# Multi-scale linear attention block with routed expert feed-forward, pipelined over images

A Trainium2 kernel in raw Bass, and a series of changes to it. Each change is traced through the code, then its result is given.

The kernel runs eight images as a software pipeline: step s does the qkv projection of image s except channel tiles 4 and 5, which follow in step s + 1, attention work of image s - 1, the second branch, projection and routing of image s - 2, and the expert feed-forward of image s - 3. `schedule` builds one item list per kind of step, and the tensor, scalar and gpsimd engines walk that list in order, while the vector engine runs a loop over depthwise taps with small tasks at fixed counts. Matrix results pass through the two PSUM banks `wbk`; `bank_filled` and `bank_drained` count fills and drains, and `FIL`, `NF` and `base` turn an item into its count. Feed-forward features go through `hb`, `gh` and `gl` in slots of `GB`, ordered by `g_high`, `g_scaled` and `g_low`, and are summed in `acc`. Most other order comes from counting semaphores such as `taps`, `tap_added`, `rden_made`, `route` and `out_made`, whose targets are computed from the image number.

## The inputs

The reference program's inputs, by name, type and shape:

~~~text
x: float32 [8, 256, 32, 32]
L0_conv_qkv_w: float32 [768, 256, 1, 1]
L0_conv_agg_dw_w: float32 [768, 1, 5, 5]
L0_conv_agg_pw_w: float32 [768, 8, 1, 1]
L0_conv_proj_w: float32 [256, 512, 1, 1]
L0_conv_bn_gamma: float32 [256]
L0_conv_bn_beta: float32 [256]
L0_conv_bn_mean: float32 [256]
L0_conv_bn_var: float32 [256]
L0_ffn_router_w: float32 [11, 256]
L0_ffn_W1: float32 [6, 256, 341]
L0_ffn_b1: float32 [6, 341]
L0_ffn_W2: float32 [6, 341, 256]
L0_ffn_b2: float32 [6, 256]
~~~

## The kernel

This version passes the check below. Parts that the changes do not touch are left out, as marked.

~~~python
import numpy as np
from contextlib import ExitStack
import concourse.bass as bass
from concourse import mybir
F32 = mybir.dt.float32
F16 = mybir.dt.float16
U32 = mybir.dt.uint32
ALU = mybir.AluOpType
ACT = mybir.ActivationFunctionType
AX_X = mybir.AxisListType.X
P = 128
B, C, HH, WW = 8, 256, 32, 32
T = HH * WW
CT = C // P
QKV = 3 * C
QT = QKV // P
DIM = 8
TAPS = 5
E, F = 6, 341
FT = (E * F + P - 1) // P
NP_ = 11
CH = 512
NCH = T // CH
TT = T // P
HG = P // DIM
RD = P + HG
WB = 2
GB = 4
LAG = 3
X_SCALE, W_SCALE, G_SCALE = 256.0, 64.0, 16.0
LN_C_EPS, LN_T_EPS, ATT_EPS, BN_EPS = 1e-6, 1e-5, 1e-15, 1e-5
CENTER = (TAPS // 2) * TAPS + TAPS // 2
LAST_TAP = CENTER + 1
BASE_TAPS = [CENTER + TAPS, CENTER - TAPS, CENTER - 1, CENTER + 2 * TAPS, CENTER - 2 * TAPS, CENTER - 2]
def base_taps(first, m):
    return (0 if m < 2 else len(BASE_TAPS)) if first else 3
def tap_order(first, pair):
    skip = BASE_TAPS[:base_taps(first, 2 * pair)] + [CENTER, LAST_TAP]
    return [CENTER] + [t for t in range(TAPS * TAPS) if t not in skip] + [LAST_TAP, None]
def tap_ops(first, pair):
    return sum(2 * len(tap_order(first, p)) for p in range(pair))
def schedule(a, d, c, f):
    o = []
    todo = list(range(NCH * FT)) if f else []
    def second(n):
        o.append(("second", n))
        if n % FT == FT - 1:
            o.append(("final", n // FT))
    def ffn(k):
        for _ in range(k):
            if todo:
                n = todo.pop(0)
                o.append(("ffn", n))
                if n > 0:
                    o.append(("gsplit", n - 1))
                if n >= LAG:
                    second(n - LAG)
    def with_base(items):
        for item in items:
            o.append(item)
            o.extend(waiting[:at_a_time])
            del waiting[:at_a_time]
    def qkv(m):
        with_base(("qkv", m, ch) for ch in range(NCH))
    def agg(*ms):
        o.extend(("agg", m, ch) for m in ms for ch in range(NCH))
    first = d and not c
    waiting = [("base", 1, m, i) for m in range(2, QT) for i in range(base_taps(first, m))] if d else []
    at_a_time = 6 if first else 1
    def spread_out(items, every):
        for n, item in enumerate(items):
            o.append(item)
            if n % every == every - 1:
                ffn(1)
# ... lines 75 to 113 left out
    if d:
        spread_out([("tok", t) for t in range(2, TT)], 1)
        with_base([("kv", 0, 0), ("kv", 0, 1)])
        o.append(("mask", 0))
    if c:
        o.extend([("stats", 1, 0), ("rnorm", 1)])
    ffn(1)
    if d:
        spread_out([("att", 0, t) for t in range(TT)], 1)
        o.append(("scale", 0))
    if c:
        o.extend([("rbc", 1, ch) for ch in range(NCH)] + [("apply", 1)])
    ffn(2)
    if d:
        o.extend(("back", 0, ch, g) for ch in range(NCH) for g in range(2))
    if c:
        o.extend([("high", 1), ("low", 1)])
    ffn(1)
    if a:
        qkv(0)
    if c:
        o.append(("usum",))
    if a:
        qkv(1)
    if c:
        o.append(("logits",))
    ffn(1)
    o.extend(waiting)
    if d:
        agg(0, 1)
    waiting = [("base", 0, m, i) for m in range(2) for i in range(base_taps(not d, m))] if a else []
    ffn(2)
    if a:
        qkv(2)
    if d:
        with_base(("agg", m, ch) for m in (2, 3) for ch in range(NCH))
    o.extend(waiting)
    if c and not a:
        o.append(("exp",))
    ffn(len(todo))
    if f:
        o.append(("gsplit", NCH * FT - 1))
        second(NCH * FT - LAG)
    for ch in range(NCH):
        if a:
            o.append(("qkv", 3, ch))
        if f:
            second(NCH * FT - LAG + 1 + ch)
    if c and a:
        o.append(("exp",))
    return o
BANKED = ("qkv", "agg", "kv", "stats", "rbc", "att", "back", "proj", "tok", "logits", "ffn")
def fills(order):
    return {it: n for n, it in enumerate([it for it in order if it[0] in BANKED])}
def past(s, k):
    return not isinstance(s, int) or s >= k
def build(nc, x, w_qkv, w_dw, w_pw, w_proj, bn, bn_rows, w_router, w1, b1, w2, b2, parts, out):
    with ExitStack() as ctx:
        def sb(name, shape, dt=F32):
            return ctx.enter_context(nc.sbuf_tensor(name, shape, dt))
        def sem(name):
            return ctx.enter_context(nc.semaphore(name))
# ... lines 176 to 232 left out
        dacc = ctx.enter_context(nc.psum_tensor("dacc", [P, 2, T], F32))
        acc = ctx.enter_context(nc.psum_tensor("acc", [P, CT, CH], F32))
        wbk = [ctx.enter_context(nc.psum_tensor(f"wbk{i}", [P, CH], F32)) for i in range(WB)]
# ... lines 236 to 286 left out
        SEED = 4
        NB = CT * NCH
        ROUTE = 13
        block = ctx.enter_context(nc.Block())
        KINDS = [(1, 0, 0, 0), (1, 1, 0, 0), (1, 1, 1, 0), (1, 1, 1, 1), (0, 1, 1, 1), (0, 0, 1, 1), (0, 0, 0, 1)]
        FULL = KINDS[3]
        ORD = {k: schedule(*k) for k in KINDS}
        FIL = {k: fills(o) for k, o in ORD.items()}
        NF = {k: len(f) for k, f in FIL.items()}
        assert all(n % WB == 0 for n in NF.values()) and B % 2 == 0
        def tail(kind, s, it):
            before = FULL if kind == FULL and past(s, 4) else KINDS[KINDS.index(kind) - 1]
            return NF[before] - (FIL[before][it] + 1)
        def is_first(j):
            return isinstance(j, int) and j == 0
        def taps_done(j, pair):
            if is_first(j):
                return tap_ops(True, pair)
            return j * tap_ops(False, QT // 2) + (tap_ops(True, QT // 2) - tap_ops(False, QT // 2)
                                                  + tap_ops(False, pair))
        def base_done(j, m):
            def before(first, m):
                return sum(base_taps(first, i) for i in range(m))
            if is_first(j):
                return before(True, m)
            return j * before(False, QT) + (before(True, QT) - before(False, QT) + before(False, m))
        def drained_qkv(kind, s, base, d, m):
            if d == 1 and m < 4:
                return base - tail(kind, s, ("qkv", m, NCH - 1))
            return base + (FIL[kind]["qkv", m, NCH - 1] + 1)
        def clip(tap):
            dy, dx = tap // TAPS - TAPS // 2, tap % TAPS - TAPS // 2
            oy, iy, ny = max(0, -dy), max(0, dy), HH - abs(dy)
            ox, ix, nx = max(0, -dx), max(0, dx), WW - abs(dx)
            return (slice(oy, oy + ny), slice(ox, ox + nx)), (slice(iy, iy + ny), slice(ix, ix + nx))
        def run_steps(eng, step, peeled=4):
            base = 0
            for s in range(peeled):
                step(KINDS[min(s, 3)], s, s % 2, base)
                base += NF[KINDS[min(s, 3)]]
            pairs = (B - 4) // 2
            with eng.Fori(0, pairs) as it:
                step(FULL, it * 2 + peeled, peeled % 2, it * (2 * NF[FULL]) + base)
                step(FULL, it * 2 + (peeled + 1), 1 - peeled % 2, it * (2 * NF[FULL]) + (base + NF[FULL]))
            base += 2 * pairs * NF[FULL]
            for s in range(peeled + 2 * pairs, B + 3):
                kind = KINDS[max(3, 4 + s - B)]
                step(kind, s, s % 2, base)
                base += NF[kind]
        @block.sync
        def _(sp):
# ... lines 338 to 357 left out
            def step(kind, s, par, base):
# ... lines 359 to 362 left out
                if kind[3]:
                    jf = s - 3
                    yr = yrs[1 - par]
                    for c in range(NCH):
                        sp.wait_ge(out_made, jf * NB + (SEED + (c + 1) * CT))
                        sp.dma_start(out[bass.ds(jf, 1), :, c * CH:(c + 1) * CH].rearrange("o (k p) n -> p (o k) n", p=P),
                                     yr[:, :, c * CH:(c + 1) * CH]).then_inc(out_stored, 16)
                    if not isinstance(s, int) or s <= B:
                        sp.wait_ge(out_stored, jf * (16 * NCH) + 16 * NCH)
                        sp.dma_start(yr[:], x[bass.ds(s - 1, 1)].rearrange("o (k p) n -> p (o k) n", p=P)
                                     ).then_inc(yr_loaded, 16)
            run_steps(sp, step, peeled=3)
            sp.wait_ge(out_stored, B * NCH * 16)
        @block.tensor
        def _(pe):
            pe.wait_ge(wq_loaded, 16)
            pe.wait_ge(mean_made, 1)
            for dst, lo, hi in ((wbk[0][:, :], 0, CH), (wbk[1][:, 0:QKV - CH], CH, QKV)):
                for k in range(CT):
                    last = nc.tensor.matmul(dst, mean_w[:], wqr[:, k, lo:hi], start=(k == 0), stop=(k == CT - 1))
            last.then_inc(q_means, 1)
            pe.wait_ge(w1_loaded, 32)
            af = dacc[:].rearrange("p a (b n) -> p (a b) n", n=CH)
            for n in range(FT * P // CH):
# ... lines 387 to 391 left out
            last.then_inc(w1_means, 1)
            pe.wait_ge(q_centred, 4)
            pe.wait_ge(consts_made, 1)
            def step(kind, s, par, base):
                j = s - 2
                jf = s - 3
                n = 0
                if kind == KINDS[1]:
                    pe.wait_ge(weights_ready, 1)
                for it in ORD[kind]:
                    what = it[0]
                    if what == "second":
                        second(kind, jf, base, it[1])
                        continue
                    if what not in BANKED:
                        continue
                    if not isinstance(base, int) or base + n - (WB - 1) > 0:
                        pe.wait_ge(bank_drained, base + (n - (WB - 1)))
                    b = wbk[n % WB]
                    n += 1
                    if what == "qkv":
                        m, c = it[1:]
                        if m == 0 and c == 0:
                            pe.wait_ge(low_made[0], s * 2 + 2)
                            if kind == KINDS[0]:
                                pe.wait_ge(q_split, 1)
                        last = split_product(b[:], wqh, wql, xh, xl, m, c)
                    elif what == "agg":
                        m, c = it[1:]
                        if m % 2 == 0 and c == 0:
                            jj = j if m == 4 else s - 1
                            pe.wait_ge(taps, taps_done(jj, m // 2 + 1))
                        if m < 2:
                            last = nc.tensor.matmul(b[:], pw[:, m, :], dwo[:, m, c * CH:(c + 1) * CH],
# ... lines 426 to 431 left out
                    elif what == "tok":
                        t = it[1]
                        if t == 0:
                            pe.wait_ge(bank_drained, base + (FIL[kind]["qkv", 5, NCH - 1] + 1))
                        for i in range(4):
                            last = nc.tensor.transpose(b[:, i * P:(i + 1) * P], qkvs[:, 2 + i, t * P:(t + 1) * P],
                                                       ident[:])
                    elif what == "kv":
                        h, g = it[1:]
                        if g == 0:
                            src = ("agg", 5, NCH - 1) if h else ("tok", TT - 1)
                            pe.wait_ge(bank_drained, base + (FIL[kind][src] + 1))
                        for t in range(TT):
                            last = nc.tensor.matmul(b[:, 0:P + 1], kt[:, t, g, :], vt[:, t, g, 0:P + 1],
                                                    start=(t == 0), stop=(t == TT - 1))
                    elif what == "att":
                        h, t = it[1:]
                        if t == 0:
                            pe.wait_ge(kvm_made[h], (s - 1 - h) * 4 + 4)
                            if h == 0:
                                pe.wait_ge(q_relued, s * 2)
                        for g in range(2):
                            last = nc.tensor.matmul(b[:, g * RD:(g + 1) * RD], qr[:, g, t * P:(t + 1) * P],
                                                    kvm[:, g, :], start=True, stop=True)
                    elif what == "back":
                        h, c, g = it[1:]
                        if g == 0:
                            pe.wait_ge(att_scaled[h], (s - 1 - h) * 2 + (c + 1))
                        for i in range(CH // P):
                            last = nc.tensor.transpose(b[:, i * P:(i + 1) * P], kt[:, c * (CH // P) + i, g, :],
                                                       ident[:])
                    elif what == "proj":
                        c, m = it[1:]
                        if c == 0 and m == 0:
                            pe.wait_ge(bank_drained, base + (FIL[kind]["back", 1, NCH - 1, 1] + 1))
                        for k in range(2 * CT):
                            last = nc.tensor.matmul(b[:], wp[:, k, m * P:(m + 1) * P],
                                                    (ac, qr)[k // CT][:, k % CT, c * CH:(c + 1) * CH],
                                                    start=(k == 0), stop=(k == 2 * CT - 1))
                    elif what == "stats":
# ... lines 472 to 474 left out
                        for q in src:
                            pe.wait_ge(summed[L], jj * 2 + (q + 1))
                            data = rb[:, :] if q == 0 else nrm[:, 0, :]
                            for t in range(TT):
                                last = nc.tensor.matmul(b[:, q * TT + t:q * TT + t + 1], data[:, t * P:(t + 1) * P],
                                                        mean_w[:, 0:1], start=True, stop=True)
                    elif what == "rbc":
                        L, c = it[1:]
                        if c == 0:
                            pe.wait_ge(diag_made[L], (s if L == 0 else j) + 1)
                        last = nc.tensor.matmul(b[:], spread[:], rb[:, c * CH:(c + 1) * CH], start=True, stop=True)
                    elif what == "logits":
                        pe.wait_ge(u_made, j * 2 + 2)
                        for k in range(CT):
                            last = nc.tensor.matmul(b[:, 0:NP_], us[:, k:k + 1].to_broadcast([P, P]), rws[:, k, :],
                                                    start=(k == 0), stop=(k == CT - 1))
                    elif what == "ffn":
                        f = it[1]
                        c, t = f // FT, f % FT
                        if f == 0:
                            pe.wait_ge(low_made[1], jf * 2 + 2)
                        last = split_product(b[:], w1h, w1l, ths[1 - par], tls[1 - par], t, c)
                    last.then_inc(bank_filled, 1)
            def split_product(dst, wh, wl, dh, dl, m, c):
                parts = [(w, d, k) for w, d in ((wh, dh), (wh, dl), (wl, dh)) for k in range(CT)]
                for i, (w, d, k) in enumerate(parts):
                    last = nc.tensor.matmul(dst, w[:, k, m * P:(m + 1) * P], d[:, k, c * CH:(c + 1) * CH],
                                            start=(i == 0), stop=(i == len(parts) - 1))
                return last
            def second(kind, jf, base, f):
                c, t = f // FT, f % FT
                pe.wait_ge(g_low, jf * (NCH * FT) + (f + 1))
                if t == 0:
                    pe.wait_ge(acc_drained, jf * NB + (SEED + c * CT))
                for m in range(CT):
                    for i, (w, d) in enumerate(((w2h, gh), (w2h, gl), (w2l, gh))):
                        last = nc.tensor.matmul(acc[:, m, :], w[:, t, m * P:(m + 1) * P], d[:, f % GB, :],
                                                start=(t == 0 and i == 0), stop=(t == FT - 1 and i == 2),
                                                skip_group_check=True)
                if t == FT - 1:
                    last.then_inc(summed_up, 1)
            run_steps(pe, step)
        @block.scalar
        def _(act):
            act.wait_ge(consts_made, 1)
            act.sem_inc(acc_drained, SEED)
            def step(kind, s, par, base):
# ... lines 522 to 525 left out
                if kind == KINDS[1]:
                    act.wait_ge(weights_ready, 1)
                for it in ORD[kind]:
                    what = it[0]
                    if what == "weights":
                        if it[1] == 0:
                            act.wait_ge(q_centred, 4)
                            nc.scalar.activation(wqh[:], wqr, ACT.Copy, scale=W_SCALE).then_inc(q_high, 1)
                            act.wait_ge(setup_dve, 2)
                            nc.scalar.activation(bnr[:, 1, :], bnr[:, 1, :], ACT.Sqrt).then_inc(bn_root, 1)
                            nc.scalar.activation(bnc[:, 3, :], bnc[:, 3, :], ACT.Sqrt).then_inc(bn_root, 1)
                        else:
                            act.wait_ge(w1_centred, 4)
                            nc.scalar.activation(w1h[:], w1r, ACT.Copy, scale=W_SCALE).then_inc(w_high, 1)
                            act.wait_ge(w2_loaded, 32)
                            for i in range(2):
                                nc.scalar.activation(w2h[:, i * (FT // 2):(i + 1) * (FT // 2)], w2r[i], ACT.Copy,
                                                     scale=W_SCALE).then_inc(w_high, 1)
                        continue
                    if what == "base":
# ... lines 546 to 550 left out
                        if i == 0:
                            act.wait_ge(bank_drained, drained_qkv(kind, s, base, d, m))
                            (oy, ox), (iy, ix) = clip(BASE_TAPS[0])
                            d3 = dwo[:, m, :].rearrange("p (y x) -> p y x", x=WW)
                            ins = nc.scalar.activation(d3[:, oy, :], x3[:, iy, :], ACT.Copy, scale=w)
                        else:
                            if not (is_first(jj) and done == 0 and i == 1):
                                act.wait_ge(tap_added, done + (i - 1))
                            ins = nc.scalar.activation(tapb[:, i % 2, :], qkvs[:, m, :], ACT.Copy, scale=w)
                        ins.then_inc(tap_scaled, 1)
                        continue
                    if what == "high":
                        L = it[1]
                        for m in range(CT):
                            act.wait_ge(normed[L], (j if L else s) * 2 + (m + 1))
                            nc.scalar.activation((ths[par] if L else xh)[:, m, :], nrm[:, m, :], ACT.Copy
                                                 ).then_inc(high_made[L], 1)
                        continue
                    if what == "gsplit":
                        f = it[1]
                        if f == 0:
                            act.wait_ge(route, jf * ROUTE + ROUTE)
                        act.wait_ge(bank_drained, base + (FIL[kind]["ffn", f] + 1))
                        w = ewg[1 - par][:, f % FT:f % FT + 1]
                        nc.scalar.activation(gh[:, f % GB, :], hb[:, f % GB, :], ACT.Copy, scale=w).then_inc(g_high, 1)
                        continue
                    if what == "squares":
                        L = it[1]
                        if L == 0:
                            act.wait_ge(x_loaded, s * 16 + 16)
                        for m in range(CT):
                            if L == 1:
                                act.wait_ge(y_made, j * NB + NB)
                            elif past(s, 3):
                                act.wait_ge(low_made[1], s * 2 - 4)
                            nc.scalar.activation(nrm[:, m, :], (xa, yr)[L][:, m, :], ACT.Square).then_inc(squared[L], 1)
                        continue
# ... lines 588 to 591 left out
                    if what == "usum":
                        for m in range(CT):
                            act.wait_ge(normed[1], j * 2 + 2)
                            if m:
                                act.wait_ge(u_made, j * 2 + m)
                            nc.scalar.activation(rb[:, :], nrm[:, m, :], ACT.Copy, scale=1.0 / (T * X_SCALE),
                                                 accum_out=us[:, m:m + 1]).then_inc(u_made, 1)
                        continue
                    if what == "exp":
                        act.wait_ge(max_made, j + 1)
                        nc.scalar.activation(ex[:, 0:NP_], lg[:, 0:NP_], ACT.Exp, bias=rt[:, 0:1],
                                             accum_out=rt[:, 1:2]).then_inc(exp_made, 1)
                        nc.scalar.activation(rt[:, 2:4], mx[:, 0:2], ACT.Exp, bias=rt[:, 0:1]).then_inc(exp_made, 1)
                        continue
                    if what == "final":
                        c = it[1]
                        act.wait_ge(summed_up, jf * NCH + (c + 1))
                        for m in range(CT):
                            if c == 0 and kind[2]:
                                act.wait_ge(y_made, j * NB + NB)
                            act.wait_ge(out_made, jf * NB + (SEED + c * CT + m - 1))
                            nc.scalar.activation(sum_b[:, m, :], acc[:, m, :], ACT.Identity,
                                                 scale=1.0 / (W_SCALE * G_SCALE),
                                                 bias=obs[1 - par][:, m:m + 1]).then_inc(acc_drained, 1)
                        continue
                    if what not in BANKED:
                        continue
                    act.wait_ge(bank_filled, base + (n + 1))
                    b = wbk[n % WB]
                    n += 1
                    if what == "qkv":
                        m, c = it[1:]
                        if c == 0 and m % 2 == 0:
                            if m == 4 and past(s, 2):
                                act.wait_ge(taps, taps_done(j, 3))
                            if m < 4 and past(s, 1):
                                act.wait_ge(taps, taps_done(s - 1, m // 2 + 1))
                            if m == 0 and past(s, 1):
                                act.wait_ge(q_relued, s * 2)
                        last = nc.scalar.activation(qkvs[:, m, c * CH:(c + 1) * CH], b[:], ACT.Copy,
                                                    scale=1.0 / (X_SCALE * W_SCALE))
# ... lines 633 to 653 left out
                        last = nc.scalar.activation(den[:, t, :, :], bt[:, :, P:RD], ACT.Copy, bias=ATT_EPS)
                    elif what == "back":
                        h, c, g = it[1:]
                        last = nc.scalar.activation((ac, qr)[h][:, g, c * CH:(c + 1) * CH], b[:], ACT.Copy)
                    elif what == "proj":
                        c, m = it[1:]
                        if c > 0:
                            act.wait_ge(y_made, j * NB + (c * CT + m - 1))
                        elif kind[3]:
                            act.wait_ge(out_made, jf * NB + SEED)
                        last = nc.scalar.activation(sum_b[:, m, :], b[:], ACT.Identity, bias=pbias[:, m:m + 1])
                    elif what == "stats":
                        L, i = it[1:]
                        if L == 0:
                            last = nc.scalar.activation(st[0][:, i, :], b[:, i * TT:(i + 1) * TT], ACT.Copy)
                        else:
                            last = nc.scalar.activation(st[1][:].rearrange("p a b -> p (a b)"), b[:, 0:2 * TT], ACT.Copy)
                    elif what == "rbc":
                        L, c = it[1:]
# ... lines 673 to 675 left out
                    elif what == "ffn":
                        f = it[1]
                        last = nc.scalar.activation(hb[:, f % GB, :], b[:], ACT.Gelu, bias=b1s[:, f % FT:f % FT + 1],
                                                    scale=1.0 / (X_SCALE * W_SCALE))
                    last.then_inc(bank_drained, 1)
            run_steps(act, step)
        @block.gpsimd
        def _(pool):
            chain = [0]
            def after(ins):
                chain[0] += 1
                ins.then_inc(setup_pool, 1)
                pool.wait_ge(setup_pool, chain[0])
            nc.gpsimd.memset(mean_w[:], 1.0 / C).then_inc(mean_made, 1)
            after(nc.gpsimd.memset(ident[:], 0.0))
# ... lines 691 to 706 left out
            def norm_sums(L, s, jj, src):
                if L == 0:
                    pool.wait_ge(x_loaded, jj * 16 + 16)
                else:
                    pool.wait_ge(y_made, jj * NB + NB)
                if past(s, 3):
                    pool.wait_ge(u_made, s * 2 - 4)
                nc.gpsimd.tensor_tensor(rb[:, :], src[:, 0, :], src[:, 1, :], ALU.add).then_inc(summed[L], 1)
                pool.wait_ge(squared[L], jj * 2 + 2)
                nc.gpsimd.tensor_tensor(nrm[:, 0, :], nrm[:, 0, :], nrm[:, 1, :], ALU.add).then_inc(summed[L], 1)
# ... lines 717 to 733 left out
            def norm_apply(L, src, kind, base):
                pool.wait_ge(bank_drained, base + (FIL[kind]["rbc", L, NCH - 1] + 1))
                for m in range(CT):
                    nc.gpsimd.tensor_tensor(nrm[:, m, :], src[:, m, :], rb[:, :], ALU.mult).then_inc(normed[L], 1)
            def mask_kv(h, kind, base):
                pool.wait_ge(bank_drained, base + (FIL[kind]["kv", h, 1] + 1))
                pool.sem_inc(pool_gate, 1)
                for g in range(2):
                    nc.gpsimd.tensor_tensor(kvm[:, g, 0:P], kvr[:, g, 0:P], blk[:], ALU.mult).then_inc(kvm_made[h], 1)
                    nc.gpsimd.tensor_scalar(kvm[:, g, P:RD], hm[:], kvr[:, g, P:P + 1], 0.0, ALU.mult, ALU.add
                                            ).then_inc(kvm_made[h], 1)
            def scale_att(h, jj):
                for c in range(NCH):
                    pool.wait_ge(rden_made[h], jj * 2 + (c + 1))
                    tl = slice(c * (CH // P), (c + 1) * (CH // P))
                    v = kt[:, tl].rearrange("p t g (h i) -> p (t g h) i", i=DIM)
                    r = den[:, tl].rearrange("p t g h -> p (t g h)").unsqueeze(2).to_broadcast([P, CH // P * 2 * HG, DIM])
                    nc.gpsimd.tensor_tensor(v, v, r, ALU.mult).then_inc(att_scaled[h], 1)
            def lows(L, jj, high, low):
                for m in range(CT):
                    pool.wait_ge(high_made[L], jj * 2 + (m + 1))
                    nc.gpsimd.tensor_tensor(low[:, m, :], nrm[:, m, :], high[:, m, :], ALU.subtract
                                            ).then_inc(low_made[L], 1)
            def step(kind, s, par, base):
                j = s - 2
                jf = s - 3
                for it in ORD[kind]:
# ... lines 761 to 763 left out
                    elif what == "base":
                        d, m, i = it[1:]
                        done = base_done(s - d, m)
                        pool.wait_ge(tap_scaled, done + (i + 1))
                        d3 = dwo[:, m, :].rearrange("p (y x) -> p y x", x=WW)
                        if i == 0:
                            pool.sem_inc(pool_gate, 1)
                            ins = nc.gpsimd.memset(d3[:, HH - 1:HH, :], 0.0)
                        else:
                            pool.wait_ge(tap_added, done + i)
                            (oy, ox), (iy, ix) = clip(BASE_TAPS[i])
                            t3 = tapb[:, i % 2, :].rearrange("p (y x) -> p y x", x=WW)
                            ins = nc.gpsimd.tensor_tensor(d3[:, oy, ox], d3[:, oy, ox], t3[:, iy, ix], ALU.add)
                        ins.then_inc(tap_added, 1)
                    elif what == "low":
                        L = it[1]
# ... lines 780 to 782 left out
                    elif what == "apply":
                        L = it[1]
# ... lines 785 to 789 left out
                    elif what == "proj":
                        c, m = it[1:]
                        if c == 0 and m == 0:
                            pool.wait_ge(yr_loaded, j * 16 + 16)
                        pool.wait_ge(bank_drained, base + (FIL[kind][it] + 1))
                        v = yrs[par][:, m, c * CH:(c + 1) * CH]
                        nc.gpsimd.tensor_tensor(v, v, sum_b[:, m, :], ALU.add).then_inc(y_made, 1)
                    elif what == "final":
                        c = it[1]
                        for m in range(CT):
                            pool.wait_ge(acc_drained, jf * NB + (SEED + c * CT + m + 1))
                            v = yrs[1 - par][:, m, c * CH:(c + 1) * CH]
                            nc.gpsimd.tensor_tensor(v, v, sum_b[:, m, :], ALU.add).then_inc(out_made, 1)
                    elif what == "gsplit":
                        f = it[1]
                        pool.wait_ge(g_high, jf * (NCH * FT) + (f + 1))
                        pool.sem_inc(pool_gate, 1)
                        nc.gpsimd.tensor_scalar(hb[:, f % GB, :], hb[:, f % GB, :], ewg[1 - par][:, f % FT:f % FT + 1],
                                                0.0, ALU.mult, ALU.add).then_inc(g_scaled, 1)
                        pool.wait_ge(g_scaled, jf * (NCH * FT) + (f + 1))
                        nc.gpsimd.tensor_tensor(gl[:, f % GB, :], hb[:, f % GB, :], gh[:, f % GB, :], ALU.subtract
                                                ).then_inc(g_low, 1)
            run_steps(pool, step)
        @block.vector
        def _(dve):
            dve.wait_ge(q_means, 1)
            for k in range(CT):
                nc.vector.tensor_tensor(wqr[:, k, 0:CH], wqr[:, k, 0:CH], wbk[0][:], ALU.subtract).then_inc(q_centred, 1)
                nc.vector.tensor_tensor(wqr[:, k, CH:QKV], wqr[:, k, CH:QKV], wbk[1][:, 0:QKV - CH], ALU.subtract
# ... lines 819 to 857 left out
            def rden_task(h, c, j, par, kind, base):
                dve.wait_ge(bank_drained, base + (FIL[kind]["att", h, (c + 1) * (CH // P) - 1] + 1))
                tl = slice(c * (CH // P), (c + 1) * (CH // P))
                nc.vector.reciprocal(den[:, tl], den[:, tl]).then_inc(rden_made[h], 1)
            def max_task(j, drained):
                dve.wait_ge(bank_drained, drained)
                dve.sem_inc(dve_gate, 1)
                nc.vector.max(mx[:], lg[:]).then_inc(route, 1)
                dve.wait_ge(route, j * ROUTE + 1)
                dve.sem_inc(dve_gate, 1)
                nc.vector.max_index(ix[:], mx[:], lg[:]).then_inc(route, 1)
                nc.vector.tensor_scalar(rt[:, 0:1], mx[:, 0:1], -1.0, None, ALU.mult).then_inc(max_made, 1)
            def route_task(j):
                dve.wait_ge(exp_made, j * 2 + 2)
                nc.vector.reciprocal(rt[:, 4:5], rt[:, 1:2]).then_inc(route, 1)
                dve.wait_ge(route, j * ROUTE + 3)
                nc.vector.tensor_scalar(rt[:, 6:8], rt[:, 2:4], rt[:, 4:5], None, ALU.mult, ALU.add,
                                        accum_out=rt[:, 8:9]).then_inc(route, 1)
                nc.vector.tensor_copy(rt[:, 12:14], ix[:, 0:2]).then_inc(route, 1)
                dve.wait_ge(route, j * ROUTE + 5)
                nc.vector.reciprocal(rt[:, 9:10], rt[:, 8:9]).then_inc(route, 1)
                dve.wait_ge(route, j * ROUTE + 6)
                nc.vector.tensor_scalar(rt[:, 10:12], rt[:, 6:8], rt[:, 9:10], None, ALU.mult).then_inc(route, 1)
                dve.wait_ge(route, j * ROUTE + 7)
                for i in range(2):
                    ins = nc.vector.tensor_scalar(wsel[:, i, :], iota11[:], rt[:, 12 + i:13 + i], rt[:, 10 + i:11 + i],
                                                  ALU.is_equal, ALU.mult)
                ins.then_inc(route, 1)
                dve.wait_ge(route, j * ROUTE + 8)
                nc.vector.tensor_tensor(wsel[:, 0, :], wsel[:, 0, :], wsel[:, 1, :], ALU.add).then_inc(route, 1)
                dve.wait_ge(route, j * ROUTE + 9)
            def ew_task(j, par):
                nc.vector.tensor_tensor(ewt[:], pws[:], wsel[:, 0, :].unsqueeze(1).to_broadcast([P, FT + E, NP_]),
                                        ALU.mult).then_inc(ew_chain, 1)
                dve.wait_ge(ew_chain, j * 2 + 1)
                nc.vector.reduce_sum(ewr[:], ewt[:], axis=AX_X).then_inc(ew_chain, 1)
                dve.wait_ge(ew_chain, j * 2 + 2)
                nc.vector.scalar_tensor_tensor(out=ews[par][:], in0=ewr[:], scalar=1e-6, in1=ewr[:],
                                               op0=ALU.is_gt, op1=ALU.mult).then_inc(route, 1)
                dve.wait_ge(route, j * ROUTE + 10)
                nc.vector.tensor_tensor(obt[:], b2s[:], ews[par][:, FT:FT + E].unsqueeze(1).to_broadcast([P, CT, E]),
                                        ALU.mult).then_inc(route, 1)
                dve.wait_ge(route, j * ROUTE + 11)
                nc.vector.reduce_sum(obs[par][:], obt[:], axis=AX_X).then_inc(route, 1)
                dve.wait_ge(route, j * ROUTE + 12)
                nc.vector.tensor_scalar(ewg[par][:], ews[par][:], G_SCALE, None, ALU.mult).then_inc(route, 1)
            def route_tasks(j, par):
                route_task(j)
                ew_task(j, par)
            DIVIDE = {44: (2, 1, 0), 47: (2, 1, 1), 104: (1, 0, 0), 107: (1, 0, 1)}
            CARRIED = {8: "max", 16: "route"}
            OWN = {128: "max", 136: "route"}
            def small_tasks(n, kind, s, par, base):
                j = s - 2
                if n in DIVIDE and kind[DIVIDE[n][0]]:
                    rden_task(DIVIDE[n][1], DIVIDE[n][2], j, par, kind, base)
                if n in CARRIED and kind[3]:
                    if CARRIED[n] == "max":
                        max_task(j - 1, base - tail(kind, s, ("logits",)))
                    else:
                        route_tasks(j - 1, 1 - par)
                if n in OWN and kind[2] and not kind[0]:
                    if OWN[n] == "max":
                        max_task(j, base + (FIL[kind]["logits",] + 1))
                    else:
                        route_tasks(j, par)
            def step(kind, s, par, base):
# ... lines 925 to 933 left out
                for pair in range(QT // 2):
                    for tap in tap_order(first, pair):
                        for m in (2 * pair, 2 * pair + 1):
# ... lines 937 to 944 left out
                            elif tap == CENTER:
# ... lines 946 to 951 left out
                                else:
                                    dve.wait_ge(bank_drained, drained_qkv(kind, s, base, 1, m))
                                    ins = nc.vector.tensor_scalar(dacc[:, m % 2, :], qkvs[:, m, :], w, None, ALU.mult)
                            else:
# ... lines 956 to 978 left out
def kernel(x, L0_conv_qkv_w, L0_conv_agg_dw_w, L0_conv_agg_pw_w, L0_conv_proj_w, L0_conv_bn_gamma, L0_conv_bn_beta,
# ... lines 980 to 982 left out
    def by_part(a):
        a = np.asarray(a)
        return a.reshape(C // DIM, 3, DIM, -1).transpose(1, 0, 2, 3).reshape(QKV, -1)
# ... lines 986 to 1010 left out
    args = [nc.dram_tensor(n, a.shape, F32, kind="ExternalInput").ap() for n, a in arrays.items()]
    out = nc.dram_tensor("out", (B, C, T), F32, kind="ExternalOutput").ap()
# ... lines 1013 to 1016 left out
~~~

## The check

Each version is built for the chip and then run in the instruction-level simulator with its race detector on. The run must end, and the outputs must be finite and agree with the reference within bounds. A version can fail by a data race (a PSUM bank conflict among them), a semaphore race, a deadlock, NaN or inf, wrong values, a read of memory that it has not written, or a refusal by the build. The simulator fills memory that was never written with NaN and refuses most reads of bytes that still belong to an earlier tile.

## Change 1, to the kernel above

~~~diff
--- before.py
+++ after.py
@@ -28,6 +28,7 @@
 GB = 4
 LAG = 3
 X_SCALE, W_SCALE, G_SCALE = 256.0, 64.0, 16.0
+EARLY = 0
 LN_C_EPS, LN_T_EPS, ATT_EPS, BN_EPS = 1e-6, 1e-5, 1e-15, 1e-5
 CENTER = (TAPS // 2) * TAPS + TAPS // 2
 LAST_TAP = CENTER + 1
@@ -41,20 +42,26 @@
     return sum(2 * len(tap_order(first, p)) for p in range(pair))
 def schedule(a, d, c, f):
     o = []
-    todo = list(range(NCH * FT)) if f else []
-    def second(n):
-        o.append(("second", n))
+    first_f = EARLY if f and not d and c else 0
+    last_f = EARLY if f and d and not a else 0
+    features = [(0, n) for n in range(first_f, NCH * FT)] if f else []
+    features += [(1, n) for n in range(last_f)]
+    todo = list(features)
+    def second(k):
+        e, n = features[k]
+        o.append(("second", n, e))
         if n % FT == FT - 1:
             o.append(("final", n // FT))
     def ffn(k):
         for _ in range(k):
-            if todo:
-                n = todo.pop(0)
-                o.append(("ffn", n))
-                if n > 0:
-                    o.append(("gsplit", n - 1))
-                if n >= LAG:
-                    second(n - LAG)
+            if todo and (todo[0][0] == 0 or o.count(("exp",))):
+                k = len(features) - len(todo)
+                e, n = todo.pop(0)
+                o.append(("ffn", n, e))
+                if k > 0:
+                    o.append(("gsplit", features[k - 1][1], features[k - 1][0]))
+                if k >= LAG:
+                    second(k - LAG)
     def with_base(items):
         for item in items:
             o.append(item)
@@ -129,11 +136,10 @@
     if c:
         o.extend([("high", 1), ("low", 1)])
     ffn(1)
-    if a:
-        qkv(0)
     if c:
         o.append(("usum",))
     if a:
+        qkv(0)
         qkv(1)
     if c:
         o.append(("logits",))
@@ -152,13 +158,13 @@
         o.append(("exp",))
     ffn(len(todo))
     if f:
-        o.append(("gsplit", NCH * FT - 1))
-        second(NCH * FT - LAG)
+        o.append(("gsplit", features[-1][1], features[-1][0]))
+        second(len(features) - LAG)
     for ch in range(NCH):
         if a:
             o.append(("qkv", 3, ch))
         if f:
-            second(NCH * FT - LAG + 1 + ch)
+            second(len(features) - LAG + 1 + ch)
     if c and a:
         o.append(("exp",))
     return o
@@ -319,6 +325,9 @@
             oy, iy, ny = max(0, -dy), max(0, dy), HH - abs(dy)
             ox, ix, nx = max(0, -dx), max(0, dx), WW - abs(dx)
             return (slice(oy, oy + ny), slice(ox, ox + nx)), (slice(iy, iy + ny), slice(ix, ix + nx))
+        def final_first(kind):
+            o = ORD[kind]
+            return kind[3] and o.index(("final", 0)) < o.index(("proj", 0, 0))
         def run_steps(eng, step, peeled=4):
             base = 0
             for s in range(peeled):
@@ -401,7 +410,7 @@
                 for it in ORD[kind]:
                     what = it[0]
                     if what == "second":
-                        second(kind, jf, base, it[1])
+                        second(kind, jf + it[2], base, it[1])
                         continue
                     if what not in BANKED:
                         continue
@@ -489,11 +498,12 @@
                             last = nc.tensor.matmul(b[:, 0:NP_], us[:, k:k + 1].to_broadcast([P, P]), rws[:, k, :],
                                                     start=(k == 0), stop=(k == CT - 1))
                     elif what == "ffn":
-                        f = it[1]
+                        f, e = it[1:]
                         c, t = f // FT, f % FT
                         if f == 0:
-                            pe.wait_ge(low_made[1], jf * 2 + 2)
-                        last = split_product(b[:], w1h, w1l, ths[1 - par], tls[1 - par], t, c)
+                            pe.wait_ge(low_made[1], (jf + e) * 2 + 2)
+                        of = 1 - par if e == 0 else par
+                        last = split_product(b[:], w1h, w1l, ths[of], tls[of], t, c)
                     last.then_inc(bank_filled, 1)
             def split_product(dst, wh, wl, dh, dl, m, c):
                 parts = [(w, d, k) for w, d in ((wh, dh), (wh, dl), (wl, dh)) for k in range(CT)]
@@ -567,11 +577,11 @@
                                                  ).then_inc(high_made[L], 1)
                         continue
                     if what == "gsplit":
-                        f = it[1]
+                        f, e = it[1:]
                         if f == 0:
-                            act.wait_ge(route, jf * ROUTE + ROUTE)
-                        act.wait_ge(bank_drained, base + (FIL[kind]["ffn", f] + 1))
-                        w = ewg[1 - par][:, f % FT:f % FT + 1]
+                            act.wait_ge(route, (jf + e) * ROUTE + ROUTE)
+                        act.wait_ge(bank_drained, base + (FIL[kind]["ffn", f, e] + 1))
+                        w = ewg[1 - par if e == 0 else par][:, f % FT:f % FT + 1]
                         nc.scalar.activation(gh[:, f % GB, :], hb[:, f % GB, :], ACT.Copy, scale=w).then_inc(g_high, 1)
                         continue
                     if what == "squares":
@@ -607,7 +617,7 @@
                         c = it[1]
                         act.wait_ge(summed_up, jf * NCH + (c + 1))
                         for m in range(CT):
-                            if c == 0 and kind[2]:
+                            if c == 0 and kind[2] and not final_first(kind):
                                 act.wait_ge(y_made, j * NB + NB)
                             act.wait_ge(out_made, jf * NB + (SEED + c * CT + m - 1))
                             nc.scalar.activation(sum_b[:, m, :], acc[:, m, :], ACT.Identity,
~~~

The change tags each feed-forward item with an image offset `e`, adds an `EARLY` count of zero, and places `qkv(0)` after `usum`. Two things are to be checked: whether every `FIL` lookup and tuple read of `ffn`, `gsplit` and `second` items matches their new shape, and whether `usum` and `qkv(0)` in their new order leave every wait on `bank_drained`, `u_made` and `taps` reachable.

With `EARLY = 0` both `first_f` and `last_f` are 0, so `features` holds (0, 0) to (0, 31), in the order that `range(NCH * FT)` gave. `o.append(("ffn", n, e))` makes the key in `fills` a triple, and `FIL[kind]["ffn", f, e]` asks for that triple. `second` items carry `e` as `it[2]`; the scalar engine's `ffn` branch and gpsimd's `gsplit` read `it[1]`, which is still `n`. In the kernel above, `final` waits for `y_made` counts that the scalar engine's own `proj` drains must feed, so `proj` stands first, `final_first` is false and that wait stays.

`usum` is not in `BANKED`, so no fill number moves and every `bank_drained` count is unchanged. The `("high", 1)` item ahead of it already waits for `normed[1]` at `j * 2 + 2`. Its second trip waits for `u_made` at `j * 2 + 1`, raised by its first, so it needs nothing from `qkv(0)`. The drain of `qkv(0)` waits for `taps_done(s - 1, 1)`, while the printed waits on `u_made` are those of `usum`, `logits` and `norm_sums`.

Verdict: it passes the check.

Result: the version passed the check.

## Change 2, on top of change 1

This one passes the check and is taken as given; later changes start from it.

~~~diff
--- before.py
+++ after.py
@@ -32,7 +32,8 @@
 LN_C_EPS, LN_T_EPS, ATT_EPS, BN_EPS = 1e-6, 1e-5, 1e-15, 1e-5
 CENTER = (TAPS // 2) * TAPS + TAPS // 2
 LAST_TAP = CENTER + 1
-BASE_TAPS = [CENTER + TAPS, CENTER - TAPS, CENTER - 1, CENTER + 2 * TAPS, CENTER - 2 * TAPS, CENTER - 2]
+BASE_TAPS = [CENTER + TAPS, CENTER - TAPS, CENTER - 1, CENTER + 2 * TAPS, CENTER - 2 * TAPS, CENTER - 2,
+             CENTER + TAPS + 1, CENTER - TAPS - 1]
 def base_taps(first, m):
     return (0 if m < 2 else len(BASE_TAPS)) if first else 3
 def tap_order(first, pair):
@@ -54,7 +55,7 @@
             o.append(("final", n // FT))
     def ffn(k):
         for _ in range(k):
-            if todo and (todo[0][0] == 0 or o.count(("exp",))):
+            if todo:
                 k = len(features) - len(todo)
                 e, n = todo.pop(0)
                 o.append(("ffn", n, e))
@@ -670,7 +671,7 @@
                         if c > 0:
                             act.wait_ge(y_made, j * NB + (c * CT + m - 1))
                         elif kind[3]:
-                            act.wait_ge(out_made, jf * NB + SEED)
+                            act.wait_ge(out_made, jf * NB + SEED + CT * final_first(kind))
                         last = nc.scalar.activation(sum_b[:, m, :], b[:], ACT.Identity, bias=pbias[:, m:m + 1])
                     elif what == "stats":
                         L, i = it[1:]
@@ -811,12 +812,12 @@
                             v = yrs[1 - par][:, m, c * CH:(c + 1) * CH]
                             nc.gpsimd.tensor_tensor(v, v, sum_b[:, m, :], ALU.add).then_inc(out_made, 1)
                     elif what == "gsplit":
-                        f = it[1]
-                        pool.wait_ge(g_high, jf * (NCH * FT) + (f + 1))
+                        f, e = it[1:]
+                        pool.wait_ge(g_high, (jf + e) * (NCH * FT) + (f + 1))
                         pool.sem_inc(pool_gate, 1)
-                        nc.gpsimd.tensor_scalar(hb[:, f % GB, :], hb[:, f % GB, :], ewg[1 - par][:, f % FT:f % FT + 1],
+                        nc.gpsimd.tensor_scalar(hb[:, f % GB, :], hb[:, f % GB, :], ewg[1 - par if e == 0 else par][:, f % FT:f % FT + 1],
                                                 0.0, ALU.mult, ALU.add).then_inc(g_scaled, 1)
-                        pool.wait_ge(g_scaled, jf * (NCH * FT) + (f + 1))
+                        pool.wait_ge(g_scaled, (jf + e) * (NCH * FT) + (f + 1))
                         nc.gpsimd.tensor_tensor(gl[:, f % GB, :], hb[:, f % GB, :], gh[:, f % GB, :], ALU.subtract
                                                 ).then_inc(g_low, 1)
             run_steps(pool, step)
~~~

## Change 3, on top of change 2

~~~diff
--- before.py
+++ after.py
@@ -35,7 +35,7 @@
 BASE_TAPS = [CENTER + TAPS, CENTER - TAPS, CENTER - 1, CENTER + 2 * TAPS, CENTER - 2 * TAPS, CENTER - 2,
              CENTER + TAPS + 1, CENTER - TAPS - 1]
 def base_taps(first, m):
-    return (0 if m < 2 else len(BASE_TAPS)) if first else 3
+    return (0 if m < 2 else len(BASE_TAPS)) if first else 2
 def tap_order(first, pair):
     skip = BASE_TAPS[:base_taps(first, 2 * pair)] + [CENTER, LAST_TAP]
     return [CENTER] + [t for t in range(TAPS * TAPS) if t not in skip] + [LAST_TAP, None]
@@ -55,7 +55,7 @@
             o.append(("final", n // FT))
     def ffn(k):
         for _ in range(k):
-            if todo:
+            if todo and (todo[0][0] == 0 or o.count(("exp",))):
                 k = len(features) - len(todo)
                 e, n = todo.pop(0)
                 o.append(("ffn", n, e))
@@ -915,9 +915,9 @@
             def route_tasks(j, par):
                 route_task(j)
                 ew_task(j, par)
-            DIVIDE = {44: (2, 1, 0), 47: (2, 1, 1), 104: (1, 0, 0), 107: (1, 0, 1)}
+            DIVIDE = {46: (2, 1, 0), 49: (2, 1, 1), 107: (1, 0, 0), 110: (1, 0, 1)}
             CARRIED = {8: "max", 16: "route"}
-            OWN = {128: "max", 136: "route"}
+            OWN = {134: "max", 142: "route"}
             def small_tasks(n, kind, s, par, base):
                 j = s - 2
                 if n in DIVIDE and kind[DIVIDE[n][0]]:
~~~

The change lowers the base taps of later images from three to two, restores the `exp` condition in `ffn`, and moves the `DIVIDE` and `OWN` counts. Two things are to be checked: whether `tap_order`, `base_done` and `taps_done` apply and count every tap exactly once, and whether each moved task count is reached in its step without a cycle of waits.

Later images now skip two base taps, so `tap_order` has 1 + 21 + 2 = 24 entries. Per channel tile the taps are 2 base, `CENTER`, 21 others and `LAST_TAP`, which is 25. The loop has 3 * 48 = 144 trips, and the first image's has 52 + 36 + 36 = 124. `base_done(1, 0)` is 12 + 32 - 12 = 32, the additions of image 0, and `taps_done(1, 1)` is 144 + 124 - 144 + 48 = 172 = 124 + 48. The i = 1 addition on gpsimd waits for `tap_scaled` at `done + 2`, hence for both scalar engine products, and for `tap_added` at `done + 1`.

Counts 46 and 49 need `kind[2]`, so 144 trips where the step has a tap loop, and stand to the pair boundary at trip 48 as 44 and 47 stood to the one at 46; 107 and 110 lie inside 124 too; 134 and 142 act in a tap loop only at s = 8, inside 144. Counts 107 and 110 are in pair 2, whose target `taps_done(j, 3)` is awaited only one step later. At s = 8 `exp` stands behind `agg` 2 and 3, which need the first 96 trips; then `max_task` at 134 feeds `exp`, and `exp` feeds `route_tasks` at 142.

Verdict: it passes the check.

Result: the version passed the check.

## Change 4, on top of change 2

~~~diff
--- before.py
+++ after.py
@@ -55,7 +55,7 @@
             o.append(("final", n // FT))
     def ffn(k):
         for _ in range(k):
-            if todo:
+            if todo and (todo[0][0] == 0 or o.count(("exp",))):
                 k = len(features) - len(todo)
                 e, n = todo.pop(0)
                 o.append(("ffn", n, e))
@@ -128,12 +128,9 @@
     ffn(1)
     if d:
         spread_out([("att", 0, t) for t in range(TT)], 1)
-        o.append(("scale", 0))
     if c:
         o.extend([("rbc", 1, ch) for ch in range(NCH)] + [("apply", 1)])
     ffn(2)
-    if d:
-        o.extend(("back", 0, ch, g) for ch in range(NCH) for g in range(2))
     if c:
         o.extend([("high", 1), ("low", 1)])
     ffn(1)
@@ -147,7 +144,9 @@
     ffn(1)
     o.extend(waiting)
     if d:
+        o.append(("scale", 0))
         agg(0, 1)
+        o.extend(("back", 0, ch, g) for ch in range(NCH) for g in range(2))
     waiting = [("base", 0, m, i) for m in range(2) for i in range(base_taps(not d, m))] if a else []
     ffn(2)
     if a:
@@ -411,7 +410,7 @@
                 for it in ORD[kind]:
                     what = it[0]
                     if what == "second":
-                        second(kind, jf + it[2], base, it[1])
+                        second(kind, jf, base, it[1])
                         continue
                     if what not in BANKED:
                         continue
@@ -499,12 +498,11 @@
                             last = nc.tensor.matmul(b[:, 0:NP_], us[:, k:k + 1].to_broadcast([P, P]), rws[:, k, :],
                                                     start=(k == 0), stop=(k == CT - 1))
                     elif what == "ffn":
-                        f, e = it[1:]
+                        f = it[1]
                         c, t = f // FT, f % FT
                         if f == 0:
-                            pe.wait_ge(low_made[1], (jf + e) * 2 + 2)
-                        of = 1 - par if e == 0 else par
-                        last = split_product(b[:], w1h, w1l, ths[of], tls[of], t, c)
+                            pe.wait_ge(low_made[1], jf * 2 + 2)
+                        last = split_product(b[:], w1h, w1l, ths[1 - par], tls[1 - par], t, c)
                     last.then_inc(bank_filled, 1)
             def split_product(dst, wh, wl, dh, dl, m, c):
                 parts = [(w, d, k) for w, d in ((wh, dh), (wh, dl), (wl, dh)) for k in range(CT)]
@@ -915,7 +913,7 @@
             def route_tasks(j, par):
                 route_task(j)
                 ew_task(j, par)
-            DIVIDE = {44: (2, 1, 0), 47: (2, 1, 1), 104: (1, 0, 0), 107: (1, 0, 1)}
+            DIVIDE = {44: (2, 1, 0), 47: (2, 1, 1), 120: (1, 0, 0), 123: (1, 0, 1)}
             CARRIED = {8: "max", 16: "route"}
             OWN = {128: "max", 136: "route"}
             def small_tasks(n, kind, s, par, base):
~~~

The change moves `scale` and `back` of branch 0 around `agg(0, 1)`, delays two `DIVIDE` tasks, restores the `exp` condition, and drops `e` on the tensor engine. Two things are to be checked: whether counts 120 and 123 lie within every tap loop that needs them, and whether waits on `rden_made[0]`, `att_scaled[0]` and `taps` form no cycle in the new order.

With eight base taps the first image's loop has 52 + 36 + 36 = 124 trips, 0 to 123 when numbered from zero, and later loops have 138. The tasks at 120 and 123 act on `kind[1]`, in steps 1 to 8, all of which have such a loop; 123 is the last trip of the shortest. `EARLY` is 0, so the `e` that the tensor engine no longer reads was 0.

On gpsimd `scale` 0 waits for `rden_made[0]`, so for trips 120 and 123. `o.extend(waiting)` stands just ahead of it, so the `base` items of image s - 1 for m = 2 to 5 precede it; those for m = 0 and 1 belong to the step before. `rden_task` waits for `att` drains, which are earlier in the list. `agg(0, 1)` and the drain of `qkv(0)` wait for `taps_done(s - 1, 1)`, the first 46 or 52 trips. `back` then waits for `att_scaled[0]`. The chain runs from `att` through `rden_task` and `scale` to `back`, forward in list order, so it does not close. The q tiles that `agg(0, 1)` makes are read from `qr` by `att` 1, and no printed line of the items passed over writes `kt`, `den` or `ac`.

Verdict: it passes the check.

Result: the version passed the check.
